# Recommender forward pass in Bass: per-engine semaphores for the projection-weight padding, Pool ordering before the gathers, and an early ScalarE table load

A Trainium2 kernel in raw Bass, reviewed for correctness before it was run.

## The reference

~~~python
import numpy as np
import jax
import jax.numpy as jnp
def _softmax(x, axis=-1):
    return jax.nn.softmax(x, axis=axis)
def _gelu(x):
    return jax.nn.gelu(x, approximate=True)
def _silu(x):
    return jax.nn.silu(x)
def _sigmoid(x):
    return jax.nn.sigmoid(x)
def _layernorm(x, axis=-1, eps=1e-05):
    m = jnp.mean(x, axis=axis, keepdims=True)
    v = jnp.var(x, axis=axis, keepdims=True)
    return (x - m) / jnp.sqrt(v + eps)
def _scatter_add(tgt, idx, src, axis=0):
    return tgt.at[idx].add(src)
def _segment_sum(src, seg, n):
    return jax.ops.segment_sum(src, seg, n)
kernel_name = 'mk_rec_standalone_d1_rec_r8_c0e6f3'
def setup_inputs(seed: int=0):
    np.random.seed(seed)
    _w = jnp.asarray
    def _rec_inputs():
        import jax
        import jax.numpy as jnp
        _rk = jax.random.key(seed)
        r_num = -0.000520686 + 1.00062 * jax.random.normal(jax.random.fold_in(_rk, 1), (512, 256), jnp.float32)
        r_cat = jnp.stack([jax.random.randint(jax.random.fold_in(jax.random.fold_in(_rk, 2), 0), (512,), 19, 199963, jnp.int32), jax.random.randint(jax.random.fold_in(jax.random.fold_in(_rk, 2), 1), (512,), 7, 199982, jnp.int32), jax.random.randint(jax.random.fold_in(jax.random.fold_in(_rk, 2), 2), (512,), 0, 199989, jnp.int32), jax.random.randint(jax.random.fold_in(jax.random.fold_in(_rk, 2), 3), (512,), 43, 199994, jnp.int32), jax.random.randint(jax.random.fold_in(jax.random.fold_in(_rk, 2), 4), (512,), 20, 24999, jnp.int32), jax.random.randint(jax.random.fold_in(jax.random.fold_in(_rk, 2), 5), (512,), 12, 199986, jnp.int32), jax.random.randint(jax.random.fold_in(jax.random.fold_in(_rk, 2), 6), (512,), 2, 199999, jnp.int32), jax.random.randint(jax.random.fold_in(jax.random.fold_in(_rk, 2), 7), (512,), 35, 199995, jnp.int32), jax.random.randint(jax.random.fold_in(jax.random.fold_in(_rk, 2), 8), (512,), 4, 199954, jnp.int32), jax.random.randint(jax.random.fold_in(jax.random.fold_in(_rk, 2), 9), (512,), 3, 199986, jnp.int32), jax.random.randint(jax.random.fold_in(jax.random.fold_in(_rk, 2), 10), (512,), 15, 24997, jnp.int32), jax.random.randint(jax.random.fold_in(jax.random.fold_in(_rk, 2), 11), (512,), 15, 199973, jnp.int32), jax.random.randint(jax.random.fold_in(jax.random.fold_in(_rk, 2), 12), (512,), 12, 199989, jnp.int32), jax.random.randint(jax.random.fold_in(jax.random.fold_in(_rk, 2), 13), (512,), 59, 199989, jnp.int32), jax.random.randint(jax.random.fold_in(jax.random.fold_in(_rk, 2), 14), (512,), 2, 199959, jnp.int32), jax.random.randint(jax.random.fold_in(jax.random.fold_in(_rk, 2), 15), (512,), 23, 199981, jnp.int32), jax.random.randint(jax.random.fold_in(jax.random.fold_in(_rk, 2), 16), (512,), 0, 199998, jnp.int32), jax.random.randint(jax.random.fold_in(jax.random.fold_in(_rk, 2), 17), (512,), 13, 199983, jnp.int32), jax.random.randint(jax.random.fold_in(jax.random.fold_in(_rk, 2), 18), (512,), 48, 199980, jnp.int32), jax.random.randint(jax.random.fold_in(jax.random.fold_in(_rk, 2), 19), (512,), 18, 199993, jnp.int32), jax.random.randint(jax.random.fold_in(jax.random.fold_in(_rk, 2), 20), (512,), 0, 199995, jnp.int32), jax.random.randint(jax.random.fold_in(jax.random.fold_in(_rk, 2), 21), (512,), 1, 199990, jnp.int32), jax.random.randint(jax.random.fold_in(jax.random.fold_in(_rk, 2), 22), (512,), 25, 24998, jnp.int32), jax.random.randint(jax.random.fold_in(jax.random.fold_in(_rk, 2), 23), (512,), 4, 199965, jnp.int32), jax.random.randint(jax.random.fold_in(jax.random.fold_in(_rk, 2), 24), (512,), 6, 199998, jnp.int32), jax.random.randint(jax.random.fold_in(jax.random.fold_in(_rk, 2), 25), (512,), 2, 199972, jnp.int32)], axis=1)
        return (r_num, r_cat)
    r_num, r_cat = _rec_inputs()
    def _L0_rec_setup():
        import jax, jax.numpy as jnp
        import numpy as np
        B = 1024
        NUM = 256
        F = 26
        V = 25000
        E = 64
        P = 128
        BOT = [NUM, 512, 256, 128]
        N = F + 1
        _TRIU = np.triu_indices(N, k=1)
        INTER = len(_TRIU[0])
        TOP = [NUM + INTER, 512, 256, 1]
        def _leaky(x):
            return jnp.where(x > 0, x, 0.01 * x)
        def _mlp_params(key, dims, scale=0.02):
            out = []
            for i, (a, b) in enumerate(zip(dims[:-1], dims[1:])):
                k = jax.random.fold_in(key, i)
                out.append((jax.random.normal(k, (a, b), dtype=jnp.float32) * scale, jnp.zeros((b,), dtype=jnp.float32)))
            return out
        def _forward(num, cat, tables, proj_w, proj_b, bot, top):
            x = num
            for w, b in bot:
                x = _leaky(x @ w + b)
            emb = jax.vmap(lambda t, i: t[i], in_axes=(0, 1))(tables, cat)
            sp = jnp.einsum('fbe,fep->fbp', emb, proj_w) + proj_b[:, None, :]
            feats = jnp.concatenate([x[None], sp], axis=0).transpose(1, 0, 2)
            dots = jnp.einsum('bne,bme->bnm', feats, feats)
            inter = dots[:, _TRIU[0], _TRIU[1]]
            out = jnp.concatenate([inter, num], axis=1)
            for w, b in top[:-1]:
                out = _leaky(out @ w + b)
            w, b = top[-1]
            out = jax.nn.sigmoid(out @ w + b)
            return out.squeeze(1)
        key = jax.random.key(seed)
        k = jax.random.split(key, 6)
        num = jax.random.normal(k[0], (B, NUM), dtype=jnp.float32)
        cat = jax.random.randint(k[1], (B, F), 0, V)
        tables = jax.random.normal(k[2], (F, V, E), dtype=jnp.float32) * 0.02
        proj_w = jax.random.normal(k[3], (F, E, P), dtype=jnp.float32) * 0.02
        proj_b = jnp.zeros((F, P), dtype=jnp.float32)
        bot = _mlp_params(k[4], BOT)
        top = _mlp_params(k[5], TOP)
        d = dict(num=num, cat=cat, tables=tables, proj_w=proj_w, proj_b=proj_b)
        for i, (w, b) in enumerate(bot):
            d[f'bot_w{i}'] = w
            d[f'bot_b{i}'] = b
        for i, (w, b) in enumerate(top):
            d[f'top_w{i}'] = w
            d[f'top_b{i}'] = b
        return d
    _L0_rec_all = _L0_rec_setup()
    _L0_rec_in = {k: v for k, v in _L0_rec_all.items() if k in ('tables', 'proj_w', 'proj_b', 'bot_w0', 'bot_b0', 'bot_w1', 'bot_b1', 'bot_w2', 'bot_b2', 'top_w0', 'top_b0', 'top_w1', 'top_b1', 'top_w2', 'top_b2')}
    del _L0_rec_all
    return {'r_num': r_num, 'r_cat': r_cat, 'L0_rec_tables': _L0_rec_in['tables'], 'L0_rec_proj_w': _L0_rec_in['proj_w'], 'L0_rec_proj_b': _L0_rec_in['proj_b'], 'L0_rec_bot_w0': _L0_rec_in['bot_w0'], 'L0_rec_bot_b0': _L0_rec_in['bot_b0'], 'L0_rec_bot_w1': _L0_rec_in['bot_w1'], 'L0_rec_bot_b1': _L0_rec_in['bot_b1'], 'L0_rec_bot_w2': _L0_rec_in['bot_w2'], 'L0_rec_bot_b2': _L0_rec_in['bot_b2'], 'L0_rec_top_w0': _L0_rec_in['top_w0'], 'L0_rec_top_b0': _L0_rec_in['top_b0'], 'L0_rec_top_w1': _L0_rec_in['top_w1'], 'L0_rec_top_b1': _L0_rec_in['top_b1'], 'L0_rec_top_w2': _L0_rec_in['top_w2'], 'L0_rec_top_b2': _L0_rec_in['top_b2']}
def reference(r_num, r_cat, L0_rec_tables, L0_rec_proj_w, L0_rec_proj_b, L0_rec_bot_w0, L0_rec_bot_b0, L0_rec_bot_w1, L0_rec_bot_b1, L0_rec_bot_w2, L0_rec_bot_b2, L0_rec_top_w0, L0_rec_top_b0, L0_rec_top_w1, L0_rec_top_b1, L0_rec_top_w2, L0_rec_top_b2):
    import jax
    import jax.numpy as jnp
    def _L0_rec_ref(num, cat, tables, proj_w, proj_b, bot_w0, bot_b0, bot_w1, bot_b1, bot_w2, bot_b2, top_w0, top_b0, top_w1, top_b1, top_w2, top_b2):
        import jax, jax.numpy as jnp
        import numpy as np
        B = 1024
        NUM = 256
        F = 26
        V = 25000
        E = 64
        P = 128
        BOT = [NUM, 512, 256, 128]
        N = F + 1
        _TRIU = np.triu_indices(N, k=1)
        INTER = len(_TRIU[0])
        TOP = [NUM + INTER, 512, 256, 1]
        def _leaky(x):
            return jnp.where(x > 0, x, 0.01 * x)
        def _mlp_params(key, dims, scale=0.02):
            out = []
            for i, (a, b) in enumerate(zip(dims[:-1], dims[1:])):
                k = jax.random.fold_in(key, i)
                out.append((jax.random.normal(k, (a, b), dtype=jnp.float32) * scale, jnp.zeros((b,), dtype=jnp.float32)))
            return out
        def _forward(num, cat, tables, proj_w, proj_b, bot, top):
            x = num
            for w, b in bot:
                x = _leaky(x @ w + b)
            emb = jax.vmap(lambda t, i: t[i], in_axes=(0, 1))(tables, cat)
            sp = jnp.einsum('fbe,fep->fbp', emb, proj_w) + proj_b[:, None, :]
            feats = jnp.concatenate([x[None], sp], axis=0).transpose(1, 0, 2)
            dots = jnp.einsum('bne,bme->bnm', feats, feats)
            inter = dots[:, _TRIU[0], _TRIU[1]]
            out = jnp.concatenate([inter, num], axis=1)
            for w, b in top[:-1]:
                out = _leaky(out @ w + b)
            w, b = top[-1]
            out = jax.nn.sigmoid(out @ w + b)
            return out.squeeze(1)
        bot = [(bot_w0, bot_b0), (bot_w1, bot_b1), (bot_w2, bot_b2)]
        top = [(top_w0, top_b0), (top_w1, top_b1), (top_w2, top_b2)]
        return _forward(num, cat, tables, proj_w, proj_b, bot, top)
    y = _L0_rec_ref(r_num, r_cat, L0_rec_tables, L0_rec_proj_w, L0_rec_proj_b, L0_rec_bot_w0, L0_rec_bot_b0, L0_rec_bot_w1, L0_rec_bot_b1, L0_rec_bot_w2, L0_rec_bot_b2, L0_rec_top_w0, L0_rec_top_b0, L0_rec_top_w1, L0_rec_top_b1, L0_rec_top_w2, L0_rec_top_b2)
    return y
_drawn_inputs = setup_inputs
def setup_inputs(seed=0):
    import zlib
    import numpy as np
    out = dict(_drawn_inputs(seed))
    spreads = {'L0_rec_proj_b': (0.0, 0.8),
     'L0_rec_bot_b0': (0.0, 0.8),
     'L0_rec_bot_b1': (0.0, 0.8),
     'L0_rec_bot_b2': (0.0, 0.8),
     'L0_rec_top_b0': (0.0, 2.0),
     'L0_rec_top_b1': (0.0, 2.0)}
    factors = {'r_num': 6.123,
     'L0_rec_tables': 8.0,
     'L0_rec_proj_w': 8.0,
     'L0_rec_bot_w0': 8.0,
     'L0_rec_bot_w1': 8.0,
     'L0_rec_bot_w2': 8.0,
     'L0_rec_top_w0': 5.958,
     'L0_rec_top_w1': 5.481,
     'L0_rec_top_w2': 3.76}
    for name, (base, spread) in spreads.items():
        noise = np.random.default_rng([zlib.crc32(name.encode()), seed]).standard_normal(out[name].shape)
        drawn = base * np.exp(spread * noise) if base else spread * noise
        out[name] = jnp.asarray(drawn.astype(out[name].dtype))
    for name, factor in factors.items():
        out[name] = (out[name] * factor).astype(out[name].dtype)
    return out
~~~

## The kernel before

This version failed with a data race:

~~~text
RaceCondition: Serialization hazard (Pool instruction with Q7 core 4 writing SBUF partitions 64-79 then Pool instruction with Q7 core 0 writing SBUF partitions 64-79): the earlier instruction is Pool instruction #8 and engine Pool is only synchronized with Pool instructions through #7 when the current instruction issues; two Q7 cores both reading, or both writing, the same 16 SBUF partitions at the same time can corrupt data and hang the Pool engine (seen on trn2 hardware). Make the Pool engine wait for the earlier instruction's completion before it issues the current one.
Earlier instruction:
I-157 :  PL TensorScalarAffineSelect out=[dt.float32@ident_set:[[128, 128], [1, 128]]] in=[R[Pool_val_1065353216_158], dt.float32@ident_set:[[128, 128], [1, 128]]] base=0 pattern=[[-1, 128]] channel_multiplier=1 compare_op=AluOpType.not_equal fill_value=nan  update:S[ident_ready]++1
Current instruction:
I-160 :  PL Memset out=[dt.float32@wp_set+212992:[[3328, 64], [256, 13], [1, 128]]] mode=Const constant=0  update:S[wp_padded]++1
~~~

~~~python
import concourse.bass as bass
from concourse import mybir
from contextlib import ExitStack
def recommender_kernel(
    nc: bass.Bass,
    r_num: bass.AP,
    r_cat: bass.AP,
    tables: bass.AP,
    proj_w: bass.AP,
    proj_b: bass.AP,
    bot_w0: bass.AP,
    bot_b0: bass.AP,
    bot_w1: bass.AP,
    bot_b1: bass.AP,
    bot_w2: bass.AP,
    bot_b2: bass.AP,
    top_w0: bass.AP,
    top_b0: bass.AP,
    top_w1: bass.AP,
    top_b1: bass.AP,
    top_w2: bass.AP,
    top_b2: bass.AP,
    scratch: bass.AP,
    out: bass.AP,
):
    fp32 = mybir.dt.float32
    i32 = mybir.dt.int32
    u32 = mybir.dt.uint32
    ALU = mybir.AluOpType
    ACT = mybir.ActivationFunctionType
    P = 128
    BATCH, NUM = r_num.shape
    NF, VOCAB, EMB = tables.shape
    TILES = BATCH // P
    PAIRS = NF // 2
    FEATS = NF + 1
    SLOTS = 32
    QUAD = P // SLOTS
    QUADS = P // QUAD
    GROUP = 4
    GROUPS = QUADS // GROUP
    BANKS = 3
    INTER = FEATS * (FEATS - 1) // 2
    DIST = (FEATS - 1) // 2
    NPC = 9
    CHUNKS = FEATS // NPC
    ROWS = NPC * DIST
    WIDE = FEATS + DIST
    NUMC = NUM // P
    H0, H1, H2 = bot_w0.shape[1], bot_w1.shape[1], bot_w2.shape[1]
    G0, G1 = top_w0.shape[1], top_w1.shape[1]
    LEAK = 0.01
    BOT = (H0 + H1 + H2) // P
    TOP0, TOP1 = G0 // P, G1 // P
    TOP = 4
    def chunks_before(block):
        if block <= BOT:
            return block
        t, i = divmod(block - BOT, TOP)
        return BOT + (TOP0 + TOP1 + 1) * t + (0, 2, 4, 6)[i]
    DOT_GROUPS = {0: (0,), 1: (1,), 2: (2, 3), 3: (4,), 4: (5,), 5: (6, 7)}
    NUM_PAIRS, TOP0_PAIRS, TOP1_PAIR, TOP2_PAIR = (6, 7), (9, 10), 11, 12
    def row(n, m):
        return n * (FEATS - 1) - n * (n - 1) // 2 + m - n - 1
    PIECES = []
    for n in range(FEATS - 1):
        PIECES.append((row(n, n + 1), min(DIST, FEATS - 1 - n), n // NPC, n % NPC * DIST, 1))
    for m in range(DIST):
        for c in range(CHUNKS):
            lo, hi = max(m + DIST + 1, NPC * c), min(FEATS, NPC * c + NPC)
            if lo < hi:
                PIECES.append((row(m, lo), hi - lo, c, (lo - NPC * c) * DIST + FEATS + m - lo - 1, DIST - 1))
    COLUMNS, at = {}, 0
    for name, count in (("proj", NF), ("bot0", H0 // P), ("bot1", H1 // P), ("bot2", H2 // P),
                        ("top0", TOP0), ("top1", TOP1), ("last", TOP1)):
        COLUMNS[name] = slice(at, at + count)
        at += count
    NCOL = at
    table_rows = tables.rearrange("f v e -> (f v) e")
    with ExitStack() as ctx:
        def sb(name, shape, dt=fp32):
            return ctx.enter_context(nc.sbuf_tensor(name, shape, dt))
        def pb(name, shape):
            return ctx.enter_context(nc.psum_tensor(name, shape, fp32))
        def sem(name):
            return ctx.enter_context(nc.semaphore(name))
        cat = sb("cat", [P, TILES, NF], i32)
        first_row = sb("first_row", [P, NF], i32)
        wrap = sb("wrap", [P, TILES, NF])
        wrapped = sb("wrapped", [P, TILES, NF])
        clamped = sb("clamped", [P, TILES, NF])
        index = sb("index", [P, TILES, NF], i32)
        ident = sb("ident", [P, P])
        num = sb("num", [P, TILES, NUM])
        numT = sb("numT", [P, NUMC, BATCH])
        wp = sb("wp", [P, NF, P])
        wb0 = sb("wb0", [P, NUMC, H0])
        wb1 = sb("wb1", [P, H0 // P, H1])
        wb2 = sb("wb2", [P, H1 // P, H2])
        rows = sb("rows", [NCOL, P])
        cols = sb("cols", [P, NCOL])
        bt2 = sb("bt2", [1, 1])
        wt0 = sb("wt0", [ROWS, CHUNKS, G0])
        wt0n = sb("wt0n", [P, NUMC, G0])
        wt1 = sb("wt1", [P, G0 // P, G1])
        hb0 = sb("hb0", [P, H0 // P, BATCH])
        hb1 = sb("hb1", [P, H1 // P, BATCH])
        xbot = sb("xbot", [P, BATCH])
        emb = sb("emb", [P, NF, EMB])
        embT = sb("embT", [P, 2, P])
        feats = [sb(f"feats{i}", [P, P, SLOTS]) for i in range(2)]
        dots = sb("dots", [SLOTS, FEATS, P])
        inter = sb("inter", [ROWS, CHUNKS, P])
        ht0 = sb("ht0", [P, G0 // P, P])
        ht1 = sb("ht1", [P, G1 // P, P])
        bot_pre = sb("bot_pre", [P, 2, BATCH])
        top0_pre = sb("top0_pre", [P, G0 // P, P])
        top1_pre = sb("top1_pre", [P, G1 // P, P])
        score = sb("score", [1, BATCH])
        ps_t = pb("ps_t", [P, 4, P])[:, 0, :]
        ps_p = [pb(f"ps_p{i}", [P, 4, P])[:, 0:2, :] for i in range(2)]
        ps_g = [pb(f"ps_g{i}", [P, GROUP, P]) for i in range(BANKS)]
        ps_h = [pb(f"ps_h{i}", [P, 512]) for i in range(2)]
        cat_loaded = sem("cat_loaded")
        first_ready = sem("first_ready")
        index_step = sem("index_step")
        index_ready = sem("index_ready")
        num_loaded = sem("num_loaded")
        bot0_loaded = sem("bot0_loaded")
        bot1_loaded = sem("bot1_loaded")
        bot2_loaded = sem("bot2_loaded")
        rows_loaded = sem("rows_loaded")
        proj_loaded = sem("proj_loaded")
        top0_loaded = sem("top0_loaded")
        top1_loaded = sem("top1_loaded")
        ident_zeroed = sem("ident_zeroed")
        ident_ready = sem("ident_ready")
        wp_padded = sem("wp_padded")
        feats_padded = sem("feats_padded")
        cols_transposed = sem("cols_transposed")
        cols_placed = sem("cols_placed")
        gathered = [sem(f"gathered{j}") for j in range(PAIRS)]
        num_transposed = sem("num_transposed")
        num_placed = sem("num_placed")
        hidden_done = sem("hidden_done")
        hidden_read = sem("hidden_read")
        bot_placed = sem("bot_placed")
        emb_transposed = sem("emb_transposed")
        emb_placed = sem("emb_placed")
        projected = sem("projected")
        feats_placed = sem("feats_placed")
        x_placed = sem("x_placed")
        dots_done = sem("dots_done")
        dots_by_dve = sem("dots_by_dve")
        dots_by_act = sem("dots_by_act")
        dots_written = sem("dots_written")
        relaid = sem("relaid")
        top0_placed = sem("top0_placed")
        top1_placed = sem("top1_placed")
        stored = sem("stored")
        block = ctx.enter_context(nc.Block())
        def by_sample(t):
            return feats[t % 2][:].rearrange("p (q g) n -> p g q n", g=QUAD)
        def dots_block(t, group, g):
            src = ps_g[(GROUPS * t + group) % BANKS][SLOTS * g:SLOTS * g + SLOTS, :, FEATS * g:FEATS * g + FEATS]
            q0 = QUADS * g + GROUP * group
            return dots[:, :, q0:q0 + GROUP], src.rearrange("n q m -> n m q")
        by_feature = scratch[0:FEATS * WIDE * P].rearrange("(n m b) -> n m b", n=FEATS, b=P)
        by_distance = scratch.rearrange("(n d b) -> n d b", n=FEATS, b=P)
        @block.sync
        def _(sp):
            sp.dma_start(cat[:], r_cat.rearrange("(t p) f -> p t f", p=P)).then_inc(cat_loaded, 16)
            for name, vec in (("bot0", bot_b0), ("proj", proj_b), ("bot1", bot_b1), ("bot2", bot_b2),
                              ("top0", top_b0), ("top1", top_b1), ("last", top_w2)):
                if name == "last":
                    vec = vec.rearrange("(c p) o -> c (p o)", p=P)
                elif name != "proj":
                    vec = vec.rearrange("(c p) -> c p", p=P)
                sp.dma_start(rows[COLUMNS[name], :], vec).then_inc(rows_loaded, 16)
            even_odd = proj_w.rearrange("(j two) e p -> two e j p", two=2)
            wp_pairs = wp[:].rearrange("q (j two) p -> q j two p", two=2)
            for half in range(2):
                sp.dma_start(wp_pairs[EMB * half:EMB * half + EMB, :, half, :],
                             even_odd[half]).then_inc(proj_loaded, 16)
            sp.dma_start(wb1[:], bot_w1.rearrange("(c p) h -> p c h", p=P)).then_inc(bot1_loaded, 16)
            sp.dma_start(wb2[:], bot_w2.rearrange("(c p) h -> p c h", p=P)).then_inc(bot2_loaded, 16)
            sp.wait_ge(gathered[1], 32)
            sp.dma_start(bt2[:], top_b2.rearrange("(p c) -> p c", p=1)).then_inc(top1_loaded, 16)
            sp.dma_start(wt0n[:], top_w0[INTER:INTER + NUM, :].rearrange("(c p) h -> p c h", p=P)
                         ).then_inc(top0_loaded, 16)
            for first, count, c, part, step in PIECES:
                sp.dma_start(wt0[part:part + step * (count - 1) + 1:step, c, :], top_w0[first:first + count, :]
                             ).then_inc(top0_loaded, 16)
            sp.dma_start(wt1[:], top_w1.rearrange("(c p) h -> p c h", p=P)).then_inc(top1_loaded, 16)
            for t in range(TILES):
                sp.wait_ge(dots_by_dve, 2 * GROUPS * (t + 1))
                sp.wait_ge(dots_by_act, 2 * GROUPS * (t + 1))
                if t > 0:
                    sp.wait_ge(relaid, 16 * CHUNKS * t)
                sp.dma_start(by_feature[:, 0:FEATS, :], dots[0:FEATS]).then_inc(dots_written, 16)
                sp.dma_start(by_feature[:, FEATS:WIDE, :], dots[0:FEATS, 0:DIST, :]).then_inc(dots_written, 16)
                sp.wait_ge(dots_written, 32 * (t + 1))
                if t > 0:
                    sp.wait_ge(hidden_done, BOT + TOP * (t - 1) + 2)
                for c in range(CHUNKS):
                    sp.dma_start(inter[:, c, :], by_distance[NPC * c:NPC * c + NPC, 1:DIST + 1, :]
                                 ).then_inc(relaid, 16)
            sp.wait_ge(hidden_read, chunks_before(BOT + TOP * TILES))
            sp.dma_start(out.rearrange("(o b) -> o b", o=1), score[:]).then_inc(stored, 16)
            sp.wait_ge(stored, 16)
        @block.gpsimd
        def _(pool):
            nc.gpsimd.iota(first_row[:], [[VOCAB, NF]], base=0, channel_multiplier=0).then_inc(first_ready, 1)
            nc.gpsimd.memset(ident[:], 0.0).then_inc(ident_zeroed, 1)
            pool.wait_ge(ident_zeroed, 1)
            nc.gpsimd.affine_select(out=ident[:], in_=ident[:], compare_op=ALU.not_equal, fill=1.0, base=0,
                                    pattern=[[-1, P]], channel_multiplier=1).then_inc(ident_ready, 1)
            wp_pairs = wp[:].rearrange("q (j two) p -> q j two p", two=2)
            nc.gpsimd.memset(wp_pairs[EMB:P, :, 0, :], 0.0).then_inc(wp_padded, 1)
            pool.wait_ge(index_ready, 1)
            for t in range(TILES):
                for f in range(NF):
                    if t > 0 and f % 2 == 0:
                        pool.wait_ge(emb_transposed, PAIRS * (t - 1) + f // 2 + 1)
                    nc.gpsimd.indirect_dma_start(
                        emb[:, f, :], None, table_rows,
                        bass.IndirectOffsetOnAxis(ap=index[:, t, f:f + 1].bitcast(u32), axis=0),
                    ).then_inc(gathered[f // 2], 16)
        @block.scalar
        def _(act):
            act.dma_start(num[:], r_num.rearrange("(t p) c -> p t c", p=P)).then_inc(num_loaded, 16)
            act.dma_start(wb0[:], bot_w0.rearrange("(c p) h -> p c h", p=P)).then_inc(bot0_loaded, 16)
            def bias(name, h):
                return cols[:, COLUMNS[name].start + h:COLUMNS[name].start + h + 1]
            def add_bias(dst, src, column):
                return nc.scalar.activation(dst, src, ACT.Identity, bias=column)
            def bottom(i, name, h):
                act.wait_ge(hidden_done, i + 1)
                if i >= 2:
                    act.wait_ge(bot_placed, i - 1)
                add_bias(bot_pre[:, i % 2, :], ps_h[i % 2][:], bias(name, h)).then_inc(hidden_read, 1)
            def place_x(t):
                if t >= 2:
                    act.wait_ge(dots_done, GROUPS * (t - 1))
                nc.scalar.copy(by_sample(t)[:, :, :, 0],
                               xbot[:, P * t:P * t + P].rearrange("p (g q) -> p g q", g=QUAD)).then_inc(x_placed, 1)
            def place_emb(k):
                act.wait_ge(emb_transposed, k + 1)
                if k >= 2:
                    act.wait_ge(projected, k - 1)
                nc.scalar.copy(embT[:, k % 2, :], ps_t).then_inc(emb_placed, 1)
            def place_dots(t, group):
                act.wait_ge(dots_done, GROUPS * t + group + 1)
                if group == 0 and t > 0:
                    act.wait_ge(dots_written, 32 * t)
                for g in (2, 3):
                    dst, src = dots_block(t, group, g)
                    nc.scalar.copy(dst, src).then_inc(dots_by_act, 1)
            def top0(t, half):
                block = BOT + TOP * t + half
                act.wait_ge(hidden_done, block + 1)
                if t > 0 and half == 0:
                    act.wait_ge(top0_placed, TOP0 * t)
                for i in range(2):
                    h = 2 * half + i
                    add_bias(top0_pre[:, h, :], ps_h[block % 2][:, P * i:P * i + P], bias("top0", h)
                             ).then_inc(hidden_read, 1)
            def top1(t):
                block = BOT + TOP * t + 2
                act.wait_ge(hidden_done, block + 1)
                if t > 0:
                    act.wait_ge(top1_placed, TOP1 * t)
                for h in range(TOP1):
                    add_bias(top1_pre[:, h, :], ps_h[block % 2][:, P * h:P * h + P], bias("top1", h)
                             ).then_inc(hidden_read, 1)
            def top2(t):
                block = BOT + TOP * t + 3
                act.wait_ge(hidden_done, block + 1)
                nc.scalar.activation(score[0:1, P * t:P * t + P], ps_h[block % 2][0:1, 0:P], ACT.Sigmoid,
                                     bias=bt2[:]).then_inc(hidden_read, 1)
            act.wait_ge(cols_placed, 1)
            for h in range(H0 // P):
                bottom(h, "bot0", h)
            for t in range(TILES):
                if t > 0:
                    place_x(t)
                for j in range(PAIRS):
                    place_emb(PAIRS * t + j)
                    if t == 0:
                        if j in (2, 4):
                            h = j // 2 - 1
                            bottom(H0 // P + h, "bot1", h)
                        if j == 5:
                            bottom(H0 // P + H1 // P, "bot2", 0)
                            act.wait_ge(bot_placed, BOT)
                            place_x(0)
                            act.wait_ge(top1_loaded, 32)
                    else:
                        for group in DOT_GROUPS.get(j, ()):
                            place_dots(t - 1, group)
                        if j in TOP0_PAIRS:
                            top0(t - 1, TOP0_PAIRS.index(j))
                        if j == TOP1_PAIR:
                            top1(t - 1)
                        if j == TOP2_PAIR:
                            top2(t - 1)
            for group in range(GROUPS):
                place_dots(TILES - 1, group)
            for half in range(2):
                top0(TILES - 1, half)
            top1(TILES - 1)
            top2(TILES - 1)
        @block.vector
        def _(dve):
            dve.wait_ge(cat_loaded, 16)
            nc.vector.tensor_scalar(wrap[:], cat[:], 0.0, float(VOCAB), ALU.is_lt, ALU.mult).then_inc(index_step, 1)
            dve.wait_ge(index_step, 1)
            nc.vector.tensor_tensor(wrapped[:], wrap[:], cat[:], ALU.add).then_inc(index_step, 1)
            dve.wait_ge(index_step, 2)
            nc.vector.tensor_scalar(clamped[:], wrapped[:], float(VOCAB - 1), 0.0, ALU.min, ALU.max
                                    ).then_inc(index_step, 1)
            dve.wait_ge(index_step, 3)
            dve.wait_ge(first_ready, 1)
            nc.vector.tensor_tensor(index[:], clamped[:], first_row[:].unsqueeze(1).broadcast_to([P, TILES, NF]),
                                    ALU.add).then_inc(index_ready, 1)
            wp_pairs = wp[:].rearrange("q (j two) p -> q j two p", two=2)
            nc.vector.memset(wp_pairs[0:EMB, :, 1, :], 0.0).then_inc(wp_padded, 1)
            dve.wait_ge(cols_transposed, 1)
            nc.vector.tensor_copy(cols[:], ps_t[:, 0:NCOL]).then_inc(cols_placed, 1)
            for c in range(NUMC):
                dve.wait_ge(num_transposed, c + 1)
                nc.vector.tensor_copy(numT[:, c, :], ps_g[c][:].rearrange("p q b -> p (q b)")).then_inc(num_placed, 1)
            def place_feats(k):
                t, j = k // PAIRS, k % PAIRS
                dve.wait_ge(projected, k + 1)
                if t >= 2 and j == 0:
                    dve.wait_ge(dots_done, GROUPS * (t - 1))
                nc.vector.tensor_tensor(
                    by_sample(t)[:, :, :, 2 * j + 1:2 * j + 3],
                    ps_p[k % 2].rearrange("p f (g q) -> p g q f", g=QUAD),
                    cols[:, 2 * j:2 * j + 2].unsqueeze(1).unsqueeze(1).broadcast_to([P, QUAD, QUADS, 2]),
                    ALU.add).then_inc(feats_placed, 1)
            def place_dots(t, group):
                dve.wait_ge(dots_done, GROUPS * t + group + 1)
                if group == 0 and t > 0:
                    dve.wait_ge(dots_written, 32 * t)
                for g in (0, 1):
                    dst, src = dots_block(t, group, g)
                    nc.vector.tensor_copy(dst, src).then_inc(dots_by_dve, 1)
            def leaky(dst, pre):
                return nc.vector.scalar_tensor_tensor(out=dst, in0=pre, scalar=LEAK, in1=pre,
                                                      op0=ALU.mult, op1=ALU.max)
            def bottom(i, dst):
                dve.wait_ge(hidden_read, i + 1)
                leaky(dst, bot_pre[:, i % 2, :]).then_inc(bot_placed, 1)
            def top0(t, half):
                if t > 0 and half == 0:
                    dve.wait_ge(hidden_done, BOT + TOP * (t - 1) + 3)
                for h in (2 * half, 2 * half + 1):
                    dve.wait_ge(hidden_read, chunks_before(BOT + TOP * t) + h + 1)
                    leaky(ht0[:, h, :], top0_pre[:, h, :]).then_inc(top0_placed, 1)
            def top1(t):
                if t > 0:
                    dve.wait_ge(hidden_done, BOT + TOP * t)
                for h in range(TOP1):
                    dve.wait_ge(hidden_read, chunks_before(BOT + TOP * t + 2) + h + 1)
                    leaky(ht1[:, h, :], top1_pre[:, h, :]).then_inc(top1_placed, 1)
            for h in range(H0 // P):
                bottom(h, hb0[:, h, :])
            for buf in feats:
                last = nc.vector.memset(buf[:, :, FEATS:SLOTS], 0.0)
            last.then_inc(feats_padded, 1)
            dve.wait_ge(cols_placed, 1)
            for t in range(TILES):
                for j in range(PAIRS):
                    k = PAIRS * t + j
                    if k > 0:
                        place_feats(k - 1)
                    if t == 0:
                        if j in (2, 4):
                            h = j // 2 - 1
                            bottom(H0 // P + h, hb1[:, h, :])
                        if j == 5:
                            bottom(H0 // P + H1 // P, xbot[:])
                    else:
                        for group in DOT_GROUPS.get(j, ()):
                            place_dots(t - 1, group)
                        if j in TOP0_PAIRS:
                            top0(t - 1, TOP0_PAIRS.index(j))
                        if j == TOP1_PAIR:
                            top1(t - 1)
            place_feats(PAIRS * TILES - 1)
            for group in range(GROUPS):
                place_dots(TILES - 1, group)
            for half in range(2):
                top0(TILES - 1, half)
            top1(TILES - 1)
        @block.tensor
        def _(pe):
            def transpose_pair(k):
                t, j = k // PAIRS, k % PAIRS
                pe.wait_ge(gathered[j], 32 * (t + 1))
                if k > 0:
                    pe.wait_ge(emb_placed, k)
                nc.tensor.transpose(ps_t, emb[:, 2 * j:2 * j + 2, :].rearrange("p f e -> p (f e)"),
                                    ident[:]).then_inc(emb_transposed, 1)
            def project_pair(k):
                j = k % PAIRS
                pe.wait_ge(emb_placed, k + 1)
                if k >= 2:
                    pe.wait_ge(feats_placed, k - 1)
                for f in range(2):
                    last = nc.tensor.matmul(ps_p[k % 2][:, f, :], wp[:, 2 * j + f, :], embT[:, k % 2, :],
                                            start=True, stop=True)
                last.then_inc(projected, 1)
            def free_bank(block):
                if block >= 2:
                    pe.wait_ge(hidden_read, chunks_before(block - 1))
            def bottom(i, w, h, x, start, stop):
                chunks = w.shape[1]
                for c in range(start, stop):
                    last = nc.tensor.matmul(ps_h[i % 2][:], w[:, c, P * h:P * h + P], x[:, c, :],
                                            start=(c == 0), stop=(c == chunks - 1))
                if stop == chunks:
                    last.then_inc(hidden_done, 1)
            def dot_group(t, group):
                buf = feats[t % 2]
                bank = GROUPS * t + group
                if group == 0:
                    pe.wait_ge(feats_placed, PAIRS * (t + 1))
                    pe.wait_ge(x_placed, t + 1)
                if bank >= BANKS:
                    pe.wait_ge(dots_by_dve, 2 * (bank - BANKS + 1))
                    pe.wait_ge(dots_by_act, 2 * (bank - BANKS + 1))
                for q in range(GROUP):
                    pos = QUAD * (GROUP * group + q)
                    four = buf[:, pos:pos + QUAD, :]
                    last = nc.tensor.matmul(ps_g[bank % BANKS][:, q, 0:QUAD * FEATS],
                                            four.rearrange("p g n -> p (g n)"), four[:, :, 0:FEATS],
                                            start=True, stop=True)
                last.then_inc(dots_done, 1)
            def top0_num(t, half):
                block = BOT + TOP * t + half
                free_bank(block)
                for i in range(2):
                    cs = slice(P * (2 * half + i), P * (2 * half + i) + P)
                    for c in range(NUMC):
                        nc.tensor.matmul(ps_h[block % 2][:, P * i:P * i + P], wt0n[:, c, cs],
                                         numT[:, c, P * t:P * t + P], start=(i == 0 and c == 0), stop=False)
            def top0(t, half):
                block = BOT + TOP * t + half
                if half == 0:
                    pe.wait_ge(relaid, 16 * CHUNKS * (t + 1))
                for i in range(2):
                    cs = slice(P * (2 * half + i), P * (2 * half + i) + P)
                    for c in range(CHUNKS):
                        last = nc.tensor.matmul(ps_h[block % 2][:, P * i:P * i + P], wt0[:, c, cs], inter[:, c, :],
                                                start=False, stop=(i == 1 and c == CHUNKS - 1))
                last.then_inc(hidden_done, 1)
            def top1(t):
                block = BOT + TOP * t + 2
                free_bank(block)
                for h in range(TOP1):
                    for c in range(TOP0):
                        if h == 0:
                            pe.wait_ge(top0_placed, TOP0 * t + c + 1)
                        last = nc.tensor.matmul(ps_h[block % 2][:, P * h:P * h + P], wt1[:, c, P * h:P * h + P],
                                                ht0[:, c, :], start=(h == 0 and c == 0),
                                                stop=(h == TOP1 - 1 and c == TOP0 - 1))
                last.then_inc(hidden_done, 1)
            def top2(t):
                block = BOT + TOP * t + 3
                free_bank(block)
                for c in range(TOP1):
                    pe.wait_ge(top1_placed, TOP1 * t + c + 1)
                    at = COLUMNS["last"].start + c
                    last = nc.tensor.matmul(ps_h[block % 2][0:1, 0:P], cols[:, at:at + 1], ht1[:, c, :],
                                            start=(c == 0), stop=(c == TOP1 - 1))
                last.then_inc(hidden_done, 1)
            pe.wait_ge(ident_ready, 1)
            pe.wait_ge(num_loaded, 16)
            for c in range(NUMC):
                for t in range(TILES):
                    last = nc.tensor.transpose(ps_g[c][:, t, :], num[:, t, P * c:P * c + P], ident[:])
                last.then_inc(num_transposed, 1)
            pe.wait_ge(rows_loaded, 16 * len(COLUMNS))
            nc.tensor.transpose(ps_t[:, 0:NCOL], rows[:], ident[0:NCOL, 0:NCOL]).then_inc(cols_transposed, 1)
            pe.wait_ge(num_placed, NUMC)
            pe.wait_ge(bot0_loaded, 16)
            for h in range(H0 // P):
                free_bank(h)
                bottom(h, wb0, h, numT, 0, NUMC)
            for t in range(TILES):
                for j in range(PAIRS):
                    k = PAIRS * t + j
                    if k == 0:
                        pe.wait_ge(cols_placed, 1)
                    transpose_pair(k)
                    if k == 1:
                        pe.wait_ge(proj_loaded, 32)
                        pe.wait_ge(wp_padded, 2)
                    if k > 0:
                        project_pair(k - 1)
                    if t == 0:
                        if j == 1:
                            pe.wait_ge(bot1_loaded, 16)
                            pe.wait_ge(bot_placed, H0 // P)
                        if 1 <= j <= 4:
                            h, half = (j - 1) // 2, (j - 1) % 2
                            if half == 0:
                                free_bank(H0 // P + h)
                            bottom(H0 // P + h, wb1, h, hb0, 2 * half, 2 * half + 2)
                        if j == 5:
                            pe.wait_ge(bot2_loaded, 16)
                            pe.wait_ge(bot_placed, H0 // P + H1 // P)
                            free_bank(H0 // P + H1 // P)
                            bottom(H0 // P + H1 // P, wb2, 0, hb1, 0, H1 // P)
                            pe.wait_ge(feats_padded, 1)
                    else:
                        for group in DOT_GROUPS.get(j, ()):
                            dot_group(t - 1, group)
                        if t == 1 and j == NUM_PAIRS[0]:
                            pe.wait_ge(top0_loaded, 16 * (len(PIECES) + 1))
                            pe.wait_ge(top1_loaded, 32)
                        if j in NUM_PAIRS:
                            top0_num(t - 1, NUM_PAIRS.index(j))
                        if j in TOP0_PAIRS:
                            top0(t - 1, TOP0_PAIRS.index(j))
                        if j == TOP1_PAIR:
                            top1(t - 1)
                        if j == TOP2_PAIR:
                            top2(t - 1)
            project_pair(PAIRS * TILES - 1)
            for group in range(GROUPS):
                dot_group(TILES - 1, group)
            for half in range(2):
                top0_num(TILES - 1, half)
            for half in range(2):
                top0(TILES - 1, half)
            top1(TILES - 1)
            top2(TILES - 1)
_INS = ["r_num", "r_cat", "L0_rec_tables", "L0_rec_proj_w", "L0_rec_proj_b",
        "L0_rec_bot_w0", "L0_rec_bot_b0", "L0_rec_bot_w1", "L0_rec_bot_b1", "L0_rec_bot_w2", "L0_rec_bot_b2",
        "L0_rec_top_w0", "L0_rec_top_b0", "L0_rec_top_w1", "L0_rec_top_b1", "L0_rec_top_w2", "L0_rec_top_b2"]
def kernel(**inputs):
    import numpy as _np
    import concourse.bacc as _bacc
    from concourse import mybir as _mybir
    from concourse.bass_utils import run_bass_kernel_spmd as _run
    nc = _bacc.Bacc("TRN2", target_bir_lowering=False, num_devices=1)
    arrays, args = {}, []
    for name in _INS:
        a = _np.ascontiguousarray(inputs[name])
        arrays[f"in_{name}_dram"] = a
        args.append(nc.dram_tensor(f"in_{name}_dram", a.shape, _mybir.dt.from_np(a.dtype), kind="ExternalInput").ap())
    feats = arrays["in_L0_rec_tables_dram"].shape[0] + 1
    dist, part = (feats - 1) // 2, 128
    args.append(nc.dram_tensor("scratch_dram", (feats * (feats + dist + 1) * part,), _mybir.dt.float32,
                               kind="Internal").ap())
    batch = arrays["in_r_num_dram"].shape[0]
    args.append(nc.dram_tensor("out_0_dram", (batch,), _mybir.dt.float32, kind="ExternalOutput").ap())
    recommender_kernel(nc, *args)
    r = _run(nc, [arrays], core_ids=[0])
    return r.results[0]["out_0_dram"]
~~~

## The change

The kernel runs a full recommender forward pass over four 128-sample tiles: bottom MLP, embedding gathers, paired projections, pairwise dots, then the top MLP. This change makes Pool wait for its identity-matrix write before it zeroes the upper half of the padded projection weights, and wait for that zeroing before it issues gathers. The padding semaphore becomes two, one for the Pool memset and one for the VectorE memset, and TensorE waits for both. ScalarE also loads the sigmoid table set up front, so that its copies, bias adds and final sigmoid share one set.

~~~diff
--- before.py
+++ after.py
@@ -134,9 +134,10 @@
         top0_loaded = sem("top0_loaded")
         top1_loaded = sem("top1_loaded")
         ident_zeroed = sem("ident_zeroed")
         ident_ready = sem("ident_ready")
-        wp_padded = sem("wp_padded")
+        wp_padded_low = sem("wp_padded_low")
+        wp_padded_high = sem("wp_padded_high")
         feats_padded = sem("feats_padded")
         cols_transposed = sem("cols_transposed")
         cols_placed = sem("cols_placed")
         gathered = [sem(f"gathered{j}") for j in range(PAIRS)]
@@ -215,9 +216,11 @@
             pool.wait_ge(ident_zeroed, 1)
             nc.gpsimd.affine_select(out=ident[:], in_=ident[:], compare_op=ALU.not_equal, fill=1.0, base=0,
                                     pattern=[[-1, P]], channel_multiplier=1).then_inc(ident_ready, 1)
             wp_pairs = wp[:].rearrange("q (j two) p -> q j two p", two=2)
-            nc.gpsimd.memset(wp_pairs[EMB:P, :, 0, :], 0.0).then_inc(wp_padded, 1)
+            pool.wait_ge(ident_ready, 1)
+            nc.gpsimd.memset(wp_pairs[EMB:P, :, 0, :], 0.0).then_inc(wp_padded_low, 1)
+            pool.wait_ge(wp_padded_low, 1)
             pool.wait_ge(index_ready, 1)
             for t in range(TILES):
                 for f in range(NF):
                     if t > 0 and f % 2 == 0:
@@ -277,8 +280,9 @@
                 block = BOT + TOP * t + 3
                 act.wait_ge(hidden_done, block + 1)
                 nc.scalar.activation(score[0:1, P * t:P * t + P], ps_h[block % 2][0:1, 0:P], ACT.Sigmoid,
                                      bias=bt2[:]).then_inc(hidden_read, 1)
+            nc.scalar.preload_act_table_set("sigmoid_and_others")
             act.wait_ge(cols_placed, 1)
             for h in range(H0 // P):
                 bottom(h, "bot0", h)
             for t in range(TILES):
@@ -323,9 +327,9 @@
             dve.wait_ge(first_ready, 1)
             nc.vector.tensor_tensor(index[:], clamped[:], first_row[:].unsqueeze(1).broadcast_to([P, TILES, NF]),
                                     ALU.add).then_inc(index_ready, 1)
             wp_pairs = wp[:].rearrange("q (j two) p -> q j two p", two=2)
-            nc.vector.memset(wp_pairs[0:EMB, :, 1, :], 0.0).then_inc(wp_padded, 1)
+            nc.vector.memset(wp_pairs[0:EMB, :, 1, :], 0.0).then_inc(wp_padded_high, 1)
             dve.wait_ge(cols_transposed, 1)
             nc.vector.tensor_copy(cols[:], ps_t[:, 0:NCOL]).then_inc(cols_placed, 1)
             for c in range(NUMC):
                 dve.wait_ge(num_transposed, c + 1)
@@ -497,9 +501,10 @@
                         pe.wait_ge(cols_placed, 1)
                     transpose_pair(k)
                     if k == 1:
                         pe.wait_ge(proj_loaded, 32)
-                        pe.wait_ge(wp_padded, 2)
+                        pe.wait_ge(wp_padded_low, 1)
+                        pe.wait_ge(wp_padded_high, 1)
                     if k > 0:
                         project_pair(k - 1)
                     if t == 0:
                         if j == 1:
~~~

## The check

The check is the build for the chip, then a run in the instruction-level simulator with its race detector on. The run must end, and the outputs must be finite and agree with the reference within bounds. The ways it can end:

A. it passes
B. a data race: two accesses to the same memory (SBUF, PSUM or DRAM) that nothing orders, a PSUM bank conflict among them
C. a semaphore race: a wait that different increments can meet, or an increment or clear that is not ordered with a wait and can change what the wait sees
D. deadlock or hang: instructions wait on each other for ever, whether the build finds the cycle, the simulator stops, or the run times out
E. NaN or inf turns up in an output or on the way
F. wrong values: finite, but they differ from the reference by more than the check allows
G. a read of memory that was never written or still holds another tile's data, or an access out of bounds
H. the build refuses the kernel: no space, an operand or instruction that the hardware rules do not allow, or a check of the builder such as low-precision accumulation
I. the chip stops the program with an error

## The review, before the run

**Pool order (the reported fault).** `affine_select` covers 128 partitions, while the next `memset` covers `wp_pairs[EMB:P, :, 0, :]`, 64 partitions from 64, with a different core split. `pool.wait_ge(ident_ready, 1)` now separates them. `pool.wait_ge(wp_padded_low, 1)` separates that memset from the gathers. `iota` and the `ident` memset share one 128-partition split. The gathers that follow one another are all alike, so no new core split appears later.

**Padding.** The loads write (0:64, even) and (64:128, odd). Pool writes (64:128, even) and VectorE writes (0:64, odd). These are four disjoint pieces that cover `wp`. TensorE waits on `proj_loaded` 32 and both pad semaphores before `project_pair(0)`. Each pad semaphore has one increment and waits of 1.

**Gathers.** `gathered[j]` rises by 32 per tile. Pool refills a pair only after `emb_transposed >= 13(t-1)+j+1`, so the 32(t+1) wait cannot be met early. SP's wait on `gathered[1]` at 32 is met by the first two gathers only.

**PSUM.** The tensors use 1+2+3+2 = 8 banks.
- `ps_t`: `cols_placed`, then `emb_placed` k, precede each rewrite.
- `ps_p`: `feats_placed` k-1 frees the slot.
- `ps_g`: `2 * (bank - BANKS + 1)` on both dots semaphores covers the bank's last user; `num_placed` covers the first use.
- `ps_h`: `chunks_before` gives 7, 9, 11, 13, 14 for blocks 7 to 11. Block 9 waits for 9 (block 7 read), and block 12 waits for 14 (block 10 read). The final SP wait is 7 + 4·7 = 35, equal to the total increments.

VectorE reads quadrants 0 and 1 of a dots bank while ScalarE reads 2 and 3. The Trainium skill's PSUM page says different quadrants of a bank do not collide.

**Accumulation.** `top0_num` and `top1` start only on the first matmul of the bank. That clears the written-bits of the whole bank, so the second 128 columns overwrite and then add. Other work between the halves uses other banks.

**SBUF reuse.**
- `feats`: `dots_done` 8(t-1) before tile t≥2; pad slots 27:32 are disjoint and waited on through `feats_padded`.
- `dots`: `dots_written` 32t before overwriting.
- `scratch`: `relaid` 48t before rewriting.
- `inter`: `hidden_done` BOT+4(t-1)+2.
- `ht0`, `ht1`, `bot_pre`, `top0_pre` and `top1_pre` each have a wait for the last reader.

**Deadlock.** Tracing j=0..12 for t=0 and t=1: ScalarE's `bottom(4)` at j=2 needs `hidden_done` 5, which TensorE reaches at j=2 with only `emb_placed` 2. At j=5, `bot_placed` 7 needs `projected` 5, issued earlier in the same step. Dots groups 6 and 7 need counts 8 and 10, met by groups placed through j=3. `top0` to `top2` at j=9..12 follow each `place_emb`. The tail repeats this order without a cycle.

**Layout.** `PIECES` has 26+17 = 43 entries covering 260+91 = 351 rows, which fills 3×117; the wait is 16·44. `by_distance` has row pitch 41 over pitch 40, so row n, d reads n+d ≤ 39, all written. For m=0, n=14 the partition is 77, distance 13, as required. No scratch byte is read unwritten.

**Numerics.** Indices stay below 650000, exact in fp32. The matmuls are fp32, and `max(0.01x, x)` is the leaky function. Strong saturation in the sigmoid limits the effect of summation order.

**Table load.** `Identity` and `Copy` are cheap functions, which the Trainium skill's ScalarE page says appear in every set, so one set should serve. `nc.scalar.preload_act_table_set("sigmoid_and_others")` is nevertheless the place that deserves the least trust: it is the only new builder call, and nothing shown confirms its name or argument. The rest of the builder calls already got through the build in the earlier version.

Chances: A 77%, B 7%, C 1%, D 2%, E 1%, F 3%, G 1%, H 7%, I 1%.

Forecast: A

## The result

The version passed the check.

## Why

**The reported fault.** The earlier run stopped at the Pool `Memset` on `wp_set`. The detector named Q7 core 4 writing partitions 64-79 in the `affine_select` (Pool instruction #8) and core 0 writing the same partitions in the memset. Pool was synchronized only through #7. The new `pool.wait_ge(ident_ready, 1)` stands between the two, and `ident_ready` has one increment, on the `affine_select` itself. Waiting on `ident_zeroed` again would not have helped, because that count comes from the instruction before. The two runs decide this point: the hazard was reported before, and the changed version passed.

**The split padding semaphore.** Pool now also waits for its own memset before the gathers, with `pool.wait_ge(wp_padded_low, 1)`. Under the old shared `wp_padded`, VectorE's memset could have raised the count to 1, so a Pool wait for 1 would have proved nothing about Pool's memset. With one increment on each semaphore, each wait names its producer. TensorE waits on both: `pe.wait_ge(wp_padded_low, 1)` and `pe.wait_ge(wp_padded_high, 1)`. Pool's quarter of `wp` now has a second path to the first projection: Pool issues the gathers after its own wait, and TensorE waits on `gathered[0]` before that projection.

**Feature padding.** Each dots matmul loads four samples of all 32 slots as its stationary operand, while only 27 slots hold features. The memsets of `buf[:, :, FEATS:SLOTS]` fill the rest, and `pe.wait_ge(feats_padded, 1)` comes before any `dot_group`. Only the second memset carries the increment, and the detector accepted that.

**Skewed scratch.** The tile is written at a row pitch of 40 and read at 41, so `by_distance[n, d]` lands on column n+d of feature n. The largest is 26+13 = 39, still inside the written row. `sp.wait_ge(dots_written, 32 * (t + 1))` orders the two writes before the reads, and `sp.wait_ge(relaid, 16 * CHUNKS * t)` orders the reads before the next tile's writes. Reading at the written pitch would have paired the dot products of every feature row after row 0 with the wrong rows of `top_w0` (not run).

**Shared accumulation bank.** In `top0_num`, `start=(i == 0 and c == 0)` sets the start flag once per bank. The second 128 columns find their bits clear and overwrite, and `top0` then adds with `start=False`. `free_bank` waits on `chunks_before(block - 1)`, which counts every chunk ScalarE must have read from the bank's last user. The final count of 7 + 4·7 = 35 equals SP's wait before the store.

**Index range.** Category ids reach almost 200000, while a table has 25000 rows. The `ALU.min` with `VOCAB - 1` keeps each gather inside its own table, and the output agreed with the reference. Without it, later features would have addressed past row 649999 (not run).

**What the evidence does not settle.** The earlier version lacks the wait before the gathers, but its run stopped at the memset ahead of them, so the necessity of that wait is unknown. The passing run shows that `preload_act_table_set` builds and does no harm to the values, not that it saves a table load. The earlier run stopped at the hazard, so only the passing run speaks for everything after that point.

## On a chip

The Trainium skill's ScalarE page says an activation missing from the active table set raises no fault and writes a wrong, smooth-looking result, though a compiler pass normally puts a load before every activation that needs one; no output above shows whether that pass ran here or whether the simulator models the active set. A chip run would therefore still have to confirm that `Identity`, the copies and `Sigmoid` are all served by the preloaded set. Nothing shown covers the chip's timing or its numerical agreement.

## The review in hindsight

The forecast was right. The deciding step was the sentence on the core split: the `affine_select` covers 128 partitions, the memset 64 starting at 64, and `pool.wait_ge(ident_ready, 1)` now separates them. The review then asked whether a different split occurs again on Pool, and counted the semaphores, banks and scratch rows with numbers instead of stopping at the repaired line.

One step is thin. "Strong saturation in the sigmoid limits the effect of summation order" is stated without any check. No value of the pre-sigmoid sum is worked out, although a rough propagation of the weight factors and bias spreads printed with the reference puts its spread in the hundreds, which supports the statement. The argument did not need it, since the fp32 matmuls and exact indices already carried the numerical case.

The distrust of `preload_act_table_set` was reasonable, being the only new builder call, and the pass closed the question of whether it builds.

## What to carry to other kernels

The hazard can exist even when the two touch different tensors, as `ident` and `wp` do here. When a wait must prove that one particular producer has finished, give that producer its own semaphore, or check that no other increment can meet the count.
